# Splitting the dense loads and stores into half blocks and interleaving them with the window loads on the sync queue

A Trainium2 kernel in raw Bass, reviewed for correctness before it was run.

## The reference

~~~python
import numpy as np
import jax
import jax.numpy as jnp
def _softmax(x, axis=-1):
    return jax.nn.softmax(x, axis=axis)
def _gelu(x):
    return jax.nn.gelu(x, approximate=True)
def _silu(x):
    return jax.nn.silu(x)
def _sigmoid(x):
    return jax.nn.sigmoid(x)
def _layernorm(x, axis=-1, eps=1e-05):
    m = jnp.mean(x, axis=axis, keepdims=True)
    v = jnp.var(x, axis=axis, keepdims=True)
    return (x - m) / jnp.sqrt(v + eps)
def _scatter_add(tgt, idx, src, axis=0):
    return tgt.at[idx].add(src)
def _segment_sum(src, seg, n):
    return jax.ops.segment_sum(src, seg, n)
kernel_name = 'mk_gnn_preln_d2_gnn_r64_59b6d0'
def setup_inputs(seed: int=0):
    np.random.seed(seed)
    _w = jnp.asarray
    def _rec_inputs():
        import jax
        import jax.numpy as jnp
        _gk = jax.random.key(seed)
        x = -0.000202 + 1 * jax.random.normal(jax.random.fold_in(_gk, 1), (100000, 64), jnp.float32)
        src = jax.random.randint(jax.random.fold_in(_gk, 2), (50000,), 0, 100000, jnp.int32)
        dst = jax.random.randint(jax.random.fold_in(_gk, 3), (50000,), 0, 100000, jnp.int32)
        _o = jnp.argsort(dst, stable=True)
        src = src[_o]
        dst = dst[_o]
        edge_attr_32 = -5.16925e-05 + 1.00005 * jax.random.normal(jax.random.fold_in(_gk, 13), (50000, 32), jnp.float32)
        return (x, src, dst, edge_attr_32)
    x, src, dst, edge_attr_32 = _rec_inputs()
    def _L0_gnn_setup():
        import jax, jax.numpy as jnp
        import numpy as np
        N_NODES = 100000
        N_EDGES = 50000
        EDGE_OUT = 32
        HID = 128
        NODE_OUT = 64
        N_GRAPHS = 16
        key = jax.random.key(seed)
        ks = jax.random.split(key, 9)
        x = jax.random.normal(ks[0], (N_NODES, 64), dtype=jnp.float32)
        edge_index = jax.random.randint(ks[1], (2, N_EDGES), 0, N_NODES, dtype=jnp.int64)
        edge_attr = jax.random.normal(ks[2], (N_EDGES, EDGE_OUT), dtype=jnp.float32)
        u = jax.random.normal(ks[3], (N_GRAPHS, 1), dtype=jnp.float32)
        batch = jnp.sort(jax.random.randint(ks[4], (N_NODES,), 0, N_GRAPHS, dtype=jnp.int64))
        d_in = 3 * EDGE_OUT + 1
        W1 = jax.random.normal(ks[5], (d_in, HID), dtype=jnp.float32) / np.sqrt(d_in)
        b1 = jnp.zeros((HID,), dtype=jnp.float32)
        W2 = jax.random.normal(ks[6], (HID, NODE_OUT), dtype=jnp.float32) / np.sqrt(HID)
        b2 = jnp.zeros((NODE_OUT,), dtype=jnp.float32)
        return {'x': x, 'edge_index': edge_index, 'edge_attr': edge_attr, 'u': u, 'batch': batch, 'W1': W1, 'b1': b1, 'W2': W2, 'b2': b2}
    _L0_gnn_all = _L0_gnn_setup()
    _L0_gnn_in = {k: v for k, v in _L0_gnn_all.items() if k in ('u', 'W1', 'b1', 'W2', 'b2')}
    del _L0_gnn_all
    def _L1_gnn_setup():
        import jax, jax.numpy as jnp
        import numpy as np
        N_NODES = 100000
        key = jax.random.key(seed)
        k1, k2, k3, k4, k5 = jax.random.split(key, 5)
        feat = jax.random.normal(k1, (N_NODES, 64), dtype=jnp.float32)
        W = jax.random.normal(k2, (64, 64), dtype=jnp.float32) * 0.125
        b = jax.random.normal(k3, (64,), dtype=jnp.float32) * 0.01
        E = 25000
        src = jax.random.randint(k4, (E,), 0, N_NODES, dtype=jnp.int32)
        dst = jax.random.randint(k5, (E,), 0, N_NODES, dtype=jnp.int32)
        return {'feat': feat, 'W': W, 'b': b, 'src': src, 'dst': dst}
    _L1_gnn_all = _L1_gnn_setup()
    _L1_gnn_in = {k: v for k, v in _L1_gnn_all.items() if k in ('W', 'b')}
    del _L1_gnn_all
    return {'x': x, 'src': src, 'dst': dst, 'edge_attr_32': edge_attr_32, 'L0_gnn_u': _L0_gnn_in['u'], 'L0_gnn_W1': _L0_gnn_in['W1'], 'L0_gnn_b1': _L0_gnn_in['b1'], 'L0_gnn_W2': _L0_gnn_in['W2'], 'L0_gnn_b2': _L0_gnn_in['b2'], 'L1_gnn_W': _L1_gnn_in['W'], 'L1_gnn_b': _L1_gnn_in['b']}
def reference(x, src, dst, edge_attr_32, L0_gnn_u, L0_gnn_W1, L0_gnn_b1, L0_gnn_W2, L0_gnn_b2, L1_gnn_W, L1_gnn_b):
    import jax
    import jax.numpy as jnp
    def _L0_gnn_ref(x, edge_index, edge_attr, u, batch, W1, b1, W2, b2):
        import jax, jax.numpy as jnp
        import numpy as np
        N_NODES = 100000
        N_EDGES = 50000
        EDGE_OUT = 32
        HID = 128
        NODE_OUT = 64
        N_GRAPHS = 16
        N = x.shape[0]
        row = edge_index[0]
        seg_sum = jax.ops.segment_sum(edge_attr, row, num_segments=N)
        seg_max = jax.ops.segment_max(edge_attr, row, num_segments=N)
        cnt = jax.ops.segment_sum(jnp.ones((edge_attr.shape[0], 1), edge_attr.dtype), row, num_segments=N)
        seg_mean = seg_sum / jnp.maximum(cnt, 1.0)
        seg_max = jnp.where(cnt > 0, seg_max, 0.0)
        h = jnp.concatenate([seg_sum, seg_max, seg_mean, u[batch]], axis=1)
        h = jax.nn.relu(h @ W1 + b1)
        return h @ W2 + b2
    def _L1_gnn_ref(feat, W, b, src, dst):
        import jax, jax.numpy as jnp
        import numpy as np
        N_NODES = 100000
        agg = jax.ops.segment_sum(feat[src], dst, num_segments=feat.shape[0])
        h = agg @ W.T + b
        return jax.nn.relu(h)
    edge_index = jnp.stack([src, dst])
    batch0 = jnp.zeros((100000,), jnp.int32)
    h = jnp.maximum(_layernorm(x, axis=-1), 0.0)
    x = x + _L0_gnn_ref(h, edge_index, edge_attr_32, L0_gnn_u, batch0, L0_gnn_W1, L0_gnn_b1, L0_gnn_W2, L0_gnn_b2)
    h = jnp.maximum(_layernorm(x, axis=-1), 0.0)
    x = x + _L1_gnn_ref(h, L1_gnn_W, L1_gnn_b, src, dst)
    return x
_drawn_inputs = setup_inputs
def setup_inputs(seed=0):
    import zlib
    import numpy as np
    out = dict(_drawn_inputs(seed))
    spreads = {'L0_gnn_b1': (0.0, 0.1), 'L0_gnn_b2': (0.0, 0.1)}
    factors = {'L1_gnn_b': 8.0}
    for name, (base, spread) in spreads.items():
        noise = np.random.default_rng([zlib.crc32(name.encode()), seed]).standard_normal(out[name].shape)
        drawn = base * np.exp(spread * noise) if base else spread * noise
        out[name] = jnp.asarray(drawn.astype(out[name].dtype))
    for name, factor in factors.items():
        out[name] = (out[name] * factor).astype(out[name].dtype)
    return out
~~~

## The kernel before

This version passed the check below.

Parts that the change does not touch are left out, as marked.

~~~python
from contextlib import ExitStack
import concourse.bass as bass
from concourse import mybir
F32 = mybir.dt.float32
I32 = mybir.dt.int32
U32 = mybir.dt.uint32
BF16 = mybir.dt.bfloat16
F16 = mybir.dt.float16
ALU = mybir.AluOpType
ACT = mybir.ActivationFunctionType
AX = mybir.AxisListType
P = 128
N = 100000
E = 50000
FE = 32
D = 64
HID = 128
EPS = 1e-5
COLS = 512
POS = P * COLS
BT = 4
BLK = BT * P
BLOCKS = -(-E // BLK)
PAIRS = BLOCKS // 2
STEP = 1024
UNIT = 128
PER = 8
WP = 112
CONST = (126, 127)
AHEAD = 2
REC = 66
KEY = 64
GROUPS = 800
SPAN = 12
LAST = BLOCKS * PER
PAD = GROUPS * UNIT
DUMMY = STEP
ROWS = BLOCKS * STEP + DUMMY
HALF_E = E // 2
LOW = 15
SPLIT = 507 * P
LOW_TOP = SPLIT + 255
HIGH_ADD = 2 ** 16 + 256 - SPLIT
BIG = 3.4028e38
XRING = 8
HRING = 2
SP_LOADS = (6, 4)
RRING = 4
WRING = 4
ORING = 3
SRC_REC, SRC_WIN, SRC_HOT, SRC_EXP, SRC_ADD, SRC_PUT = 1, 4, 6, 7, 8, 10
DST_TAKE, DST_CONV, DST_REC, DST_WIN, DST_HOT, DST_EXP, DST_ADD, DST_PUT = 1, 2, 3, 7, 9, 10, 11, 13
# ... lines 53 to 58 left out
def build(nc, x, src, dst, edge_attr, u, W1, b1, W2, b2, W, b, out):
    T = nc.dram_tensor("node_table", [ROWS, D], F32).ap()
    rows_src = nc.dram_tensor("rows_src", [3, POS], F32).ap()
    rows_dst = nc.dram_tensor("rows_dst", [1, POS], F32).ap()
    recs = [nc.dram_tensor(f"records{s}", [(BLOCKS + 1) * BLK, REC], F32).ap() for s in range(2)]
    with ExitStack() as ctx:
        def sb(name, shape, dt=F32):
            return ctx.enter_context(nc.sbuf_tensor(name, shape, dt))
        def ps(name, shape):
            return ctx.enter_context(nc.psum_tensor(name, shape, F32))
        def sem(name):
            return ctx.enter_context(nc.semaphore(name))
        def several(name, k):
            return [sem(f"{name}_{b_}") for b_ in range(k)]
        def two(name):
            return several(name, 2)
        ident = sb("ident", [P, P])
# ... lines 76 to 218 left out
        s_tail = sem("tail_filled")
        s_tt = two("to_turn")
        s_pt = two("pe_turned")
        s_pw = sem("pe_weights")
        s_flip = sem("flips_counted")
        s_keys = sem("keys_made")
        s_gi = sem("gather_indices_ready")
        s_col = sem("sorted_columns_copied")
        s_row = sem("rows_ready")
        s_rw = sem("rows_written")
        s_wts = sem("weights_ready")
        pool_blocks = sem("pool_blocks")
        pe_blocks = sem("pe_blocks")
        sp_steps = sem("sp_steps")
        s_r0 = sem("r0_ready")
        s_preset = sem("windows_preset")
        s_preset1 = sem("dst_onehots_preset")
        s_start = sem("src_starts_ready")
        gathered = several("gathered", XRING)
        rows_in = two("rows_in")
        scaled, turned, scanned, feats_ok = sem("scaled"), sem("turned"), sem("scanned"), sem("feats_ok")
        z_ok, hid_ok, m_ok = sem("z_ok"), sem("hid_ok"), sem("m_ok")
        copied = sem("records_copied")
        rec_out = several("rec_out", RRING)
        win_in = several("win_in", WRING)
        rel_ok, hot_ok, expanded, added = sem("rel_ok"), sem("hot_ok"), sem("expanded"), sem("added")
        d_in = [two(f"dense_in{s}") for s in range(2)]
        d_out = [several(f"dense_out{s}", ORING) for s in range(2)]
        stat_ok, var_ok, sd_ok, rstd_ok = sem("stat_ok"), sem("var_ok"), sem("sd_ok"), sem("rstd_ok")
        h_ok, ht_ok, hts_ok = sem("h_ok"), sem("ht_ok"), sem("hts_ok")
        g_dense_in, g_dense_ok, g_dense_out = two("g_dense_in"), two("g_dense_ok"), two("g_dense_out")
        g_row_in, g_row_ok, g_sent = two("g_row_in"), two("g_row_ok"), two("g_sent")
        g_pad, g_dst_in, g_rows_stored = sem("g_pad"), sem("g_dst_in"), sem("g_rows_stored")
        g_edge, g_source, g_x = sem("g_edge"), sem("g_source"), sem("g_x")
        g_stat, g_var, g_sd, g_rstd = sem("g_stat"), sem("g_var"), sem("g_sd"), sem("g_rstd")
        g_norm, g_h, g_ht, g_c = sem("g_norm"), sem("g_h"), sem("g_ht"), sem("g_c")
        g_agg, g_carry, g_y, g_rec, g_stored = sem("g_agg"), sem("g_carry"), sem("g_y"), sem("g_rec"), sem("g_stored")
        turn_from, moves = [], 9 * 10 // 2
        for k in range(10, 17):
            turn_from.append(moves % 2)
            moves += 1 + (k - 9)
            turn_from.append(moves % 2)
            moves += 9
        key_tiles = [kb, ka]
        sorted_in, spare = key_tiles[moves % 2], key_tiles[1 - moves % 2]
        block = ctx.enter_context(nc.Block())
        def as_row(c):
            return c.rearrange("(a n) -> a n", a=1)
        def as_rows(c):
            return c.rearrange("(p j) -> p j", j=COLS)
        def win_count(k):
            return sum(16 * PER for j in range(k % WRING, k + 1, WRING))
        def delta(k):
            side, n = divmod(k, BLOCKS)
            return p_d[side][n % len(p_d[side])][:, 0:BT * D].rearrange("p (t d) -> p t d", d=D)
        def rows_of(table, side, k):
            at = table[STEP * 2 * k:STEP * (2 * k + 2), :]
            if side == 0:
                return at.rearrange("(b p t) d -> p b (t d)", b=2, p=P)
            return at.rearrange("(s p) d -> p s d", p=P)
        def looped_rows(table, m):
            return table[bass.ds(STEP * m, STEP), :].rearrange("(q p t) d -> p q (t d)", p=P, t=2)
        def buf_rows(tile, b_=0):
            return tile[:, b_, :].rearrange("p (q r) -> p q r", q=4)
        def pair_rows(tile, side):
            if side == 0:
                return tile[:, :, :]
            return tile[:, :, :].rearrange("p b (s d) -> p (b s) d", d=D)
        left = N - (BLOCKS - 1) * STEP - 512
        def rec_rows(side, n):
            return recs[side][BLK * n:BLK * (n + 1), :].rearrange("(p t) r -> p (t r)", t=BT)
        @block.sync
        def _(sp):
            sp.wait_ge(s_pad, 1)
            full = HALF_E // COLS
            for h in range(2):
                sp.dma_start(node_i[64 * h:64 * h + full, :],
                             as_rows(src[h * HALF_E:h * HALF_E + full * COLS])).then_inc(s_src, 16)
                sp.dma_start(node_i[64 * h + full:64 * h + full + 1, 0:HALF_E - full * COLS],
                             as_row(src[h * HALF_E + full * COLS:(h + 1) * HALF_E])).then_inc(s_src, 16)
            for to, of in ((0, 0), (1, 2), (2, 1)):
                sp.dma_start(w1_s[FE * to:FE * (to + 1), :], W1[FE * of:FE * (of + 1), :]).then_inc(s_w, 16)
            sp.dma_start(w1u[:, :], W1[96, :].rearrange("(p a) -> p a", a=1)).then_inc(s_w, 16)
            sp.dma_start(b1_s[:, :], b1.rearrange("(p a) -> p a", a=1)).then_inc(s_w, 16)
            sp.dma_start(u_s[:, :], u[0:1, 0].partition_broadcast(P)).then_inc(s_w, 16)
            sp.dma_start(w2_s[:, :], W2).then_inc(s_w, 16)
            sp.dma_start(b2_bc[:, :], b2.partition_broadcast(P)).then_inc(s_w, 16)
            sp.dma_start(w_s[:, 0:D], W).then_inc(s_w, 16)
            sp.dma_start(w_s[:, D:2 * D], W).then_inc(s_w, 16)
            sp.dma_start(b_bc[:, :], b.partition_broadcast(P)).then_inc(s_w, 16)
            sp.dma_start(wb_s[D:D + 1, :], as_row(b)).then_inc(s_w, 16)
            sp.wait_ge(s_dpad, 1)
            full = E // COLS
            for t, a in ((dn_i, dst), (ds_i, src)):
                sp.dma_start(t[0:full, :], as_rows(a[0:full * COLS])).then_inc(s_dstl, 16)
                sp.dma_start(t[full:full + 1, 0:E - full * COLS], as_row(a[full * COLS:E])).then_inc(s_dstl, 16)
            sp.dma_start(pair[0:full - 1, :], as_rows(dst[COLS - 1:COLS - 1 + (full - 1) * COLS])[:, 0:2]).then_inc(s_dstl, 16)
            sp.dma_start(pair[full - 1:full, :], as_row(dst[full * COLS - 1:full * COLS + 1])).then_inc(s_dstl, 16)
            sp.wait_ge(s_const, 1)
            for s in range(2):
                sp.dma_start(recs[s][BLOCKS * BLK:, :].rearrange("(p t) r -> p (t r)", t=BT), pad_rec[:, 0:BT * REC]).then_inc(s_tail, 16)
            for t in (T, out):
                sp.dma_start(t[BLOCKS * STEP:ROWS, :].rearrange("(p c) d -> p (c d)", p=P), pad_rec[:, :]).then_inc(s_tail, 16)
            def store_row(r, tile, nth):
                sp.wait_ge(s_row, nth)
                sp.dma_start(as_rows(rows_src[r]), tile[:, :]).then_inc(s_rw, 16)
            store_row(0, tm, 1)
            store_row(2, td, 2)
            store_row(1, hb, 3)
            sp.wait_ge(s_rw, 48)
            def windows(side, m):
                g = BLOCKS * side + m
                starts = start_row[side][0:1, PER * m:PER * m + SP_LOADS[side]]
                _, at = nc.values_load_multi_w_load_instructions(starts, engines=[mybir.EngineType.SP], min_val=0, max_val=E,
                                                                 skip_runtime_bounds_check_because="each start is a count of rows, lowered to its limit on the chip")
                for n in range(AHEAD + 1) if m == 0 else [min(m + AHEAD, BLOCKS - 1)]:
                    stored = BLOCKS * side + n
                    sp.wait_ge(rec_out[stored % RRING], 16 * (stored // RRING + 1))
                if g >= WRING:
                    sp.wait_ge(expanded, g - WRING + 1)
                for q in range(SP_LOADS[side]):
                    sp.dma_start(win[g % WRING][0:WP, q, :], recs[side][bass.ds(at[q], WP), :]).then_inc(win_in[g % WRING], 16)
            def load_dense(side, k, table):
                if k >= 2 or side == 1:
                    sp.wait_ge(added, BLOCKS * side + max(2 * k - 2, 0))
                if side == 0 and k == PAIRS - 1:
                    sp.dma_start(din[k % 2][:, 0, :], x[STEP * 2 * k:STEP * (2 * k + 1), :].rearrange("(p t) d -> p (t d)", p=P)).then_inc(d_in[side][k % 2], 16)
                    sp.dma_start(din[k % 2][0:(N - STEP * (2 * k + 1)) // 8, 1, :], x[STEP * (2 * k + 1):N, :].rearrange("(p t) d -> p (t d)", t=8)).then_inc(d_in[side][k % 2], 16)
                else:
                    sp.dma_start(pair_rows(din[k % 2], side), rows_of(table, side, k)).then_inc(d_in[side][k % 2], 16)
            def store_dense(side, k, table):
                sp.wait_ge(added, BLOCKS * side + 2 * k + 2)
                sp.dma_start(rows_of(table, side, k), pair_rows(dout[k % ORING], side)).then_inc(d_out[side][k % ORING], 16)
            for k in range(2):
                sp.dma_start(c_rows[k][:, :], rows_src[:, 2 * BLK * k:2 * BLK * (k + 1)].unsqueeze(1).to_broadcast([3, FE, 2 * BLK])).then_inc(rows_in[k], 16)
            for n in range(BLOCKS + SRC_PUT + 2):
                if n == SRC_WIN:
                    sp.wait_ge(s_preset, WRING)
                    sp.wait_ge(s_tail, 64)
                    sp.wait_ge(s_start, 1)
                if (n - SRC_HOT) % 2 == 0 and valid(n - SRC_HOT):
                    load_dense(0, (n - SRC_HOT) // 2, x)
                if valid(n - SRC_WIN):
                    windows(0, n - SRC_WIN)
                if (n - SRC_PUT) % 2 == 0 and valid(n - SRC_PUT):
                    store_dense(0, (n - SRC_PUT) // 2, T)
            for b_ in range(ORING):
                sp.wait_ge(d_out[0][b_], 16 * ((PAIRS - 1 - b_) // ORING + 1))
            sp.sem_inc(table_ok, 1)
            sp.wait_ge(s_fast, 1)
            with sp.If(sp.value_load(fast[0:1, 0:1], min_val=0, max_val=1)):
                for n in range(BLOCKS + DST_PUT + 2):
                    if valid(n - DST_WIN):
                        windows(1, n - DST_WIN)
                    if (n - DST_HOT) % 2 == 0 and valid(n - DST_HOT):
                        load_dense(1, (n - DST_HOT) // 2, T)
                    if (n - DST_PUT) % 2 == 0 and valid(n - DST_PUT):
                        store_dense(1, (n - DST_PUT) // 2, out)
                for b_ in range(ORING):
                    sp.wait_ge(d_out[1][b_], 16 * ((PAIRS - 1 - b_) // ORING + 1))
            with sp.Else():
                def dense(side, table, to):
                    def step(n):
                        if table is x and isinstance(n, int):
                            sp.dma_start(buf_rows(din[0])[:, 0:2],
                                         x[N - left - 512:N - left, :].rearrange("(q p t) d -> p q (t d)", q=2, t=2)).then_inc(g_dense_in[side], 16)
                            sp.dma_start(buf_rows(din[0])[0:left // 2, 2], x[N - left:N, :].rearrange("(p t) d -> p (t d)", t=2)).then_inc(g_dense_in[side], 16)
                        else:
                            sp.dma_start(buf_rows(din[0]), looped_rows(table, n)).then_inc(g_dense_in[side], 16)
                        sp.wait_ge(g_dense_ok[side], n + 1)
                        sp.dma_start(looped_rows(to, n), buf_rows(dout[0])).then_inc(g_dense_out[side], 16)
                        sp.wait_ge(g_dense_out[side], 16 * (n + 1))
                        sp.sem_inc(sp_steps, 1)
                    with nc.sync.Fori(0, BLOCKS - 1) as n:
                        step(n)
                    step(BLOCKS - 1)
                def load_records(side):
                    with nc.sync.Fori(0, BLOCKS) as n:
                        sp.dma_start(rec[0][:, :, 0:D], recs[side][bass.ds(BLK * n, BLK), 0:D].rearrange("(p t) d -> p t d", t=BT)).then_inc(g_row_in[side], 16)
                        sp.wait_ge(g_sent[side], 16 * BT * (n + 1))
                        sp.sem_inc(sp_steps, 1)
                for slot in range(RRING):
                    sp.wait_ge(rec_out[slot], 16 * ((BLOCKS - 1 - slot) // RRING + 1))
                dense(0, x, T)
                load_records(0)
# ... lines 404 to 414 left out
                with nc.sync.Fori(0, BLOCKS) as n:
                    sp.dma_start(c_rows[0][0:D, 0:BLK], rows_dst[0, bass.ds(BLK * n, BLK)].partition_broadcast(D)).then_inc(g_c, 16)
                    sp.wait_ge(g_rec, n + 1)
                    sp.dma_start(recs[1][bass.ds(BLK * n, BLK), 0:D].rearrange("(p t) d -> p t d", t=BT), whole[:, :, :]).then_inc(g_stored, 16)
                    sp.wait_ge(g_stored, 16 * (n + 1))
                    sp.sem_inc(sp_steps, 1)
                load_records(1)
        @block.gpsimd
        def _(pool):
# ... lines 424 to 439 left out
            pool.wait_ge(s_numbers, 1)
            g.iota(limit_i[:, :], [[BLK, GROUPS // PER], [0, PER]], base=(AHEAD + 1) * BLK - 2 * WP, channel_multiplier=0).then_inc(s_numbers, 1)
            pool.wait_ge(s_numbers, 2)
            pool.wait_ge(s_keys, 1)
# ... lines 444 to 467 left out
            def gather_attr(n):
                if n >= XRING:
                    pool.wait_ge(turned, n - XRING + 1)
                for t in range(BT):
                    g.indirect_dma_start(
                        out=xa[n % XRING][:, t, 0:FE], out_offset=None, in_=edge_attr,
                        in_offset=bass.IndirectOffsetOnAxis(ap=gi[0][:, BT * n + t:BT * n + t + 1], axis=0)).then_inc(gathered[n % XRING], 16)
            def gather_x(n):
                k = BLOCKS + n
# ... lines 477 to 480 left out
                for t in range(BT):
                    g.indirect_dma_start(
                        out=xa[k % XRING][:, t, :], out_offset=None, in_=T,
                        in_offset=bass.IndirectOffsetOnAxis(ap=gi[1][:, BT * n + t:BT * n + t + 1], axis=0)).then_inc(gathered[k % XRING], 16)
            pool.wait_ge(s_gi, 1)
            for n in range(BLOCKS):
                gather_attr(n)
            for b_ in range(XRING):
                pool.wait_ge(gathered[b_], 16 * BT * len(range(b_, BLOCKS, XRING)))
            pool.wait_ge(s_base, 2)
            for r, t in enumerate(hot1):
                g.tensor_copy(t[96:P, :, :], ident[96:P, CONST[1]:CONST[1] + 1].unsqueeze(2).to_broadcast([P - 96, PER, UNIT])).then_inc(s_preset1, 1)
                pool.wait_ge(s_preset1, r + 1)
            pool.wait_ge(s_fast, 1)
# ... lines 495 to 499 left out
            with pool.Else():
                def scatter(side, table):
                    with g.Fori(0, BLOCKS) as n:
                        pool.wait_ge(g_row_ok[side], n + 1)
# ... lines 504 to 510 left out
                with g.Fori(0, BLOCKS) as n:
                    pool.wait_ge(g_edge, n + 1)
                    pool.sem_inc(pool_blocks, 1)
                    for t in range(BT):
                        g.indirect_dma_start(
                            out=source_i[:, t:t + 1], out_offset=None, in_=src.rearrange("(e a) -> e a", a=1),
                            in_offset=bass.IndirectOffsetOnAxis(ap=stage_i[:, t:t + 1], axis=0)).then_inc(g_source, 16)
                    pool.wait_ge(g_source, 16 * BT * (n + 1))
                    pool.sem_inc(pool_blocks, 1)
                    for t in range(BT):
                        g.indirect_dma_start(
                            out=xa[0][:, t, :], out_offset=None, in_=T,
                            in_offset=bass.IndirectOffsetOnAxis(ap=source_i[:, t:t + 1], axis=0)).then_inc(g_x, 16)
                scatter(1, out)
        @block.scalar
        def _(act):
# ... lines 527 to 568 left out
            for r, t in enumerate(win):
                s.copy(t[96:P, :, 0:D], added_rows[96:P, :].unsqueeze(1).to_broadcast([P - 96, PER, D])).then_inc(s_preset, 1)
                act.wait_ge(s_preset, r + 1)
            def scale_attr(n):
# ... lines 573 to 577 left out
            def upper_windows(side, m):
# ... lines 579 to 582 left out
                for n in range(AHEAD + 1) if m == 0 else [min(m + AHEAD, BLOCKS - 1)]:
                    stored = BLOCKS * side + n
                    act.wait_ge(rec_out[stored % RRING], 16 * (stored // RRING + 1))
                if g >= WRING:
                    act.wait_ge(expanded, g - WRING + 1)
                for q in range(PER - SP_LOADS[side]):
                    s.dma_start(win[g % WRING][0:WP, SP_LOADS[side] + q, :], recs[side][bass.ds(at[q], WP), :]).then_inc(win_in[g % WRING], 16)
            def load_rows(k):
                act.wait_ge(feats_ok, 2 * k - 2)
# ... lines 592 to 598 left out
            def record(side, n):
                k = BLOCKS * side + n
                act.wait_ge(m_ok, k + 1)
                if k >= RRING:
                    act.wait_ge(rec_out[k % RRING], 16 * (k // RRING))
                s.copy(rec[k % RRING][:, :, KEY], rn[side][:, BT * n:BT * (n + 1)])
                s.copy(rec[k % RRING][:, :, 0:D], delta(k)).then_inc(copied, 1)
            def store_rec(side, n):
                k = BLOCKS * side + n
                act.wait_ge(copied, k + 1)
                s.dma_start(rec_rows(side, n), rec[k % RRING][:, :, :].rearrange("p t r -> p (t r)")).then_inc(rec_out[k % RRING], 16)
            def from_columns(to, of):
                return s.copy(to[:, :].rearrange("c (n t) -> c t n", t=BT), of[:, :].rearrange("c (t n) -> c t n", n=P))
            act.wait_ge(s_pt[0], 15)
# ... lines 613 to 674 left out
        def _(dve):
# ... lines 676 to 692 left out
            def row_of_empty():
                dve.wait_ge(s_w, 192)
                link(v.scalar_tensor_tensor(bias_z[:, :], w1u[:, :], u_s[:, 0:1], b1_s[:, :], ALU.mult, ALU.add))
                v.tensor_scalar(r0[:, :], bias_z[:, :].to_broadcast([P, P]), 0.0, None, ALU.max).then_inc(s_r0, 1)
                v.tensor_scalar(relub[:, :], b_bc[:, :], 0.0, None, ALU.max)
            def weights_turned():
# ... lines 699 to 704 left out
            def positions():
# ... lines 706 to 708 left out
                link(v.tensor_scalar(next_pos[:, :], pos_f[:, :], 1.0, None, ALU.add))
            def three_parts(row, at):
                link(v.tensor_copy(part_b[0][:, :], row[:, :]))
                link(v.tensor_tensor(part_f[0][:, :], row[:, :], part_b[0][:, :], ALU.subtract))
# ... lines 713 to 744 left out
            def group_starts():
                last = LAST
                dve.wait_ge(s_near, 2)
                v.tensor_tensor(start_row[0][:, :], start_f[:, :], limit[:, :], ALU.min).then_inc(s_start, 1)
                link(v.tensor_tensor(over2[:, :], start_f[:, :], limit[:, :], ALU.is_gt))
                link(v.tensor_tensor(over[:, 0:last], start_f[:, 1:last + 1], start_f[:, 0:last], ALU.subtract))
# ... lines 751 to 753 left out
            def beside_turn(t):
# ... lines 755 to 776 left out
                elif t == 11:
                    positions()
            def permute(tile, up, down):
                v.tensor_scalar(tm[:, :].bitcast(I32), tile[:, :], 2 ** down - 1, up, ALU.bitwise_and, ALU.logical_shift_left)
                link(v.tensor_scalar(td[:, :].bitcast(I32), tile[:, :], down, 2 ** up - 1, ALU.logical_shift_right, ALU.bitwise_and))
                link(v.scalar_tensor_tensor(tile[:, :], tile[:, :], -1024, tm[:, :].bitcast(I32), ALU.bitwise_and, ALU.bitwise_or))
                link(v.tensor_tensor(tile[:, :], tile[:, :], td[:, :].bitcast(I32), ALU.bitwise_or))
            def encode():
# ... lines 785 to 789 left out
                link(v.tensor_scalar(kb[:, :], ka[:, :], psign[:, :], None, ALU.mult))
            def pairs(tile, d):
                w = tile[:, :].rearrange("p (n t d) -> p n t d", t=2, d=d)
                return w[:, :, 0, :], w[:, :, 1, :]
            def mirror(tile, m):
                w = tile[:, :].rearrange("p (n m) -> p n m", m=m)
                return w[:, :, 0:m // 2], w[:, :, m // 2:m][:, :, ::-1]
            def sort(to_turn, turned_by, beside=lambda t: None):
# ... lines 798 to 801 left out
                def finish(ins, last):
                    if last:
                        ins.then_inc(to_turn, 1)
                    else:
                        link(ins)
                def exchange(view, arg, of=None, last=False):
                    lo, hi = view(keys[0] if of is None else of, arg)
                    to_lo, to_hi = view(keys[1], arg)
# ... lines 810 to 814 left out
                    keys.reverse()
                def exchange_halves(d, of=None, half_of=None, last=False, turned_next=False):
                    lo, hi = pairs(keys[0] if of is None else of, d)
                    to_lo, to_hi = pairs(keys[1], d)
# ... lines 819 to 865 left out
                assert keys[0] is sorted_in and half[0] is half_a
            def to_columns(tile, turned_):
                return v.tensor_copy(tile[:, :].rearrange("c (n t) -> c t n", t=BT),
                                     turned_[:, :].rearrange("c (t n) -> c t n", n=P))
            def decode(side):
                link(v.tensor_scalar(srcs_i[:, :], sorted_in[:, :].bitcast(I32), 2 ** LOW - 1, None, ALU.bitwise_and))
                link(v.scalar_tensor_tensor(gidx_f[:, :], half_a[:, :], float(HALF_E), srcs_i[:, :], ALU.mult, ALU.add))
                v.tensor_scalar(gidx_f[:, :], gidx_f[:, :], float(E - 1), None, ALU.min).then_inc(s_tt[side], 1)
                link(v.tensor_scalar(node_i[:, :].bitcast(U32), sorted_in[:, :].bitcast(U32), LOW, None, ALU.logical_shift_right))
                v.tensor_scalar(nodef[:, :], node_i[:, :], -1.0, float(LOW_TOP), ALU.mult, ALU.add)
# ... lines 876 to 883 left out
            def prepare(side, ka, kb):
# ... lines 885 to 889 left out
                if side == 0:
# ... lines 891 to 897 left out
                    v.tensor_tensor_scan(pmax[0:1, 1:P + 1], row_f[0:1, 0:P], row_f[0:1, 0:P], 0.0,
                                         ALU.max, ALU.max).then_inc(s_tt[side], 1)
                v.tensor_tensor(ends[:, 0:COLS - 1], nodef[:, 0:COLS - 1], nodef[:, 1:COLS], ALU.not_equal)
                link(v.tensor_tensor(ends[:, COLS - 1:COLS], nodef[:, COLS - 1:COLS], side_in[:, 1:2], ALU.not_equal))
                if side == 0:
                    dve.wait_ge(s_pt[side], 18)
                    link(v.tensor_copy(carry_p[:, :], p_u[:, 256:257]))
                    link(v.tensor_tensor_scan(ka[:, :], kb[:, :], kb[:, :], carry_p[:, 0:1], ALU.max, ALU.max))
                    link(v.scalar_tensor_tensor(kb[:, :], ka[:, :], -1.0, next_pos[:, :], ALU.mult, ALU.add))
                    v.reciprocal(ha[:, :], kb[:, :]).then_inc(s_tt[side], 1)
# ... lines 908 to 928 left out
            def scans(n):
# ... lines 930 to 934 left out
                if n >= 2:
                    dve.wait_ge(z_ok, n - 1)
                f, c, at = feats[n % 2], c_rows[n // 2 % 2], BLK * (n % 2)
                first = carry[:, 0:1] if n == 0 else feats[(n - 1) % 2][:, BLK - 1:BLK]
                v.tensor_tensor_scan(f[0:64, :], c[0:64, at:at + BLK], p_g[n % 2][0:64, :], first[0:64],
                                     ALU.mult, ALU.add)
                v.tensor_tensor_scan(f[64:96, :], c[64:96, at:at + BLK], p_g[n % 2][0:32, :], first[64:96],
                                     ALU.min, ALU.max).then_inc(feats_ok, 1)
            def relative(side, m):
                k = BLOCKS * side + m
                dve.wait_ge(win_in[k % WRING], win_count(k))
                v.tensor_tensor(rel[k % 2][0:WP, :], win[k % WRING][0:WP, :, KEY], base_f[0:WP, PER * m:PER * (m + 1)],
                                ALU.subtract).then_inc(rel_ok, 1)
            def onehots(side, m):
                k = BLOCKS * side + m
                if m >= HRING:
                    dve.wait_ge(expanded, k - HRING + 1)
                elif side == 1:
                    dve.wait_ge(s_preset1, HRING)
                dve.wait_ge(rel_ok, k + 1)
                near = rel[k % 2][0:WP, :]
                v.tensor_tensor(hots[side][m % HRING][0:WP, :, :], nodes[0:WP, 0:UNIT].unsqueeze(1).to_broadcast([WP, PER, UNIT]),
                                near.unsqueeze(2).to_broadcast([WP, PER, UNIT]), ALU.is_equal).then_inc(hot_ok, 1)
            def add_dense(side, m):
                k, pair_, b_ = BLOCKS * side + m, m // 2, m % 2
                dve.wait_ge(expanded, k + 1)
                if b_ == 0:
                    dve.wait_ge(d_in[side][pair_ % 2], 16 * (pair_ // 2 + 1) + (16 if side == 0 and pair_ == PAIRS - 1 else 0))
                    if pair_ >= ORING:
                        dve.wait_ge(d_out[side][pair_ % ORING], 16 * (pair_ // ORING))
                to = p_e[side][m % len(p_e[side])]
                if side == 0:
                    ins = v.tensor_tensor(dout[pair_ % ORING][:, b_, :], to[:, :], din[pair_ % 2][:, b_, :], ALU.add)
                else:
                    ins = v.scalar_tensor_tensor(dout[pair_ % ORING][:, b_, :], to[:, :], 0.0, din[pair_ % 2][:, b_, :], ALU.max, ALU.add)
                ins.then_inc(added, 1)
            dve.wait_ge(s_cast, 2)
            dve.wait_ge(s_near, 1)
            link(v.tensor_copy(nodes, node_of[:, :]))
            for n in range(BLOCKS + SRC_ADD):
                if valid(n):
                    scans(n)
                if valid(n - SRC_ADD):
                    add_dense(0, n - SRC_ADD)
                if valid(n - SRC_HOT):
                    relative(0, n - SRC_HOT)
                    onehots(0, n - SRC_HOT)
                if n == 0:
                    dst_group_starts()
                if n == 1:
                    rows_above()
                if n == 3:
                    group_starts()
                    v.reduce_sum(wrong1[:, :], wrong[:, :], AX.X).then_inc(s_wrong, 1)
# ... lines 989 to 993 left out
            links = step[0]
            with dve.If(dve.value_load(fast[0:1, 0:1], min_val=0, max_val=1)):
                def moments(n):
                    k = BLOCKS + n
# ... lines 998 to 1015 left out
                for n in range(BLOCKS + DST_ADD):
                    if valid(n):
                        moments(n)
                    if valid(n - DST_HOT):
                        relative(1, n - DST_HOT)
                    if valid(n - DST_HOT):
                        onehots(1, n - DST_HOT)
                    if valid(n):
                        normalize(n)
                    if valid(n - DST_ADD):
                        add_dense(1, n - DST_ADD)
            with dve.Else():
                step[0] = links
                dve.wait_ge(s_col, 2)
                def dense(side, row):
                    def step(n, parts=1):
                        dve.wait_ge(g_dense_in[side], 16 * (n + parts))
                        v.tensor_tensor(dout[0][:, 0, :].rearrange("p (q d) -> p q d", d=D),
                                        din[0][:, 0, :].rearrange("p (q d) -> p q d", d=D),
                                        row[:, :].unsqueeze(1).to_broadcast([P, 2 * BT, D]), ALU.add).then_inc(g_dense_ok[side], 1)
# ... lines 1036 to 1040 left out
                def stage_rows(side):
                    with v.Fori(0, BLOCKS) as n:
                        dve.wait_ge(g_row_in[side], 16 * (n + 1))
                        v.tensor_copy(whole[:, :, :], rec[0][:, :, 0:D])
                        v.tensor_copy(stage_i[:, :], sx[:, bass.ds(BT * n, BT)]).then_inc(g_row_ok[side], 1)
                        dve.wait_ge(g_sent[side], 16 * BT * (n + 1))
                        v.tensor_copy(rowmax[:, :], eps_t[:, :])
# ... lines 1048 to 1060 left out
                with v.Fori(0, BLOCKS) as n:
                    v.tensor_copy(stage_i[:, :], gi[1][:, bass.ds(BT * n, BT)]).then_inc(g_edge, 1)
                    dve.wait_ge(g_x, 16 * BT * (n + 1))
                    for t in range(BT):
# ... lines 1065 to 1083 left out
                    v.scalar_tensor_tensor(whole[:, :, :], p_m[0][:, 0:BT * D].rearrange("p (t d) -> p t d", d=D), 0.0,
                                           relub[:, :].unsqueeze(1).to_broadcast([P, BT, D]),
                                           ALU.max, ALU.subtract).then_inc(g_rec, 1)
                    dve.wait_ge(g_stored, 16 * (n + 1))
                    v.tensor_copy(rowmax[:, :], eps_t[:, :])
# ... lines 1089 to 1092 left out
        def _(pe):
            mm = nc.tensor.matmul
            tr = nc.tensor.transpose
            pe.wait_ge(s_const, 1)
            def turn(to, of):
                for q in range(BT):
                    last = tr(to[:, q * P:(q + 1) * P], of[:, q * P:(q + 1) * P], ident[:, :])
                return last
            def turn_columns(to, of):
                for t in range(BT):
                    last = tr(to[:, t * P:(t + 1) * P], of[:, t::BT], ident[:, :])
# ... lines 1104 to 1169 left out
            def expand(side, m):
# ... lines 1171 to 1173 left out
                if side == 1 or m >= 2:
                    pe.wait_ge(added, max(k - len(ring) + 1, BLOCKS * side))
                stream(to, BLK)
                pe.wait_ge(hot_ok, k + 1)
                for s in range(PER):
                    last = mm(to[:, D * s:D * (s + 1)], hots[side][m % HRING][:, s, :], win[k % WRING][:, s, 0:D], start=True, stop=True)
                last.then_inc(expanded, 1)
            def stream(bank, width):
                mm(bank[:, 0:width], one[:, :], one[:, :].unsqueeze(1).to_broadcast([P, width // P, P]), start=True, stop=True)
# ... lines 1183 to 1198 left out
            with pe.If(pe.value_load(fast[0:1, 0:1], min_val=0, max_val=1)):
# ... lines 1200 to 1206 left out
                def conv(n):
                    k = BLOCKS + n
                    pe.wait_ge(hts_ok, n + 1)
                    pe.wait_ge(copied, max(k - 1, BLOCKS))
                    for h in range(2):
                        last = mm(p_d[1][n % 2][:, P * h:P * (h + 1)], agg[n % 2][:, P * h:P * (h + 1)], wd[:, :, :].rearrange("p t d -> p (t d)"),
                                  start=True, stop=True)
                    last.then_inc(m_ok, 1)
                for n in range(BLOCKS + DST_EXP):
                    if valid(n - DST_EXP):
                        expand(1, n - DST_EXP)
                    if valid(n - DST_EXP) and valid(n - DST_EXP + 1):
                        pe.wait_ge(added, max(BLOCKS + n - DST_EXP + 1 - len(p_e[1]) + 1, BLOCKS))
                        stream(p_e[1][(n - DST_EXP + 1) % len(p_e[1])], BLK // 2)
                    if valid(n - DST_CONV):
# ... lines 1222 to 1240 left out
_INS = ['x', 'src', 'dst', 'edge_attr_32', 'L0_gnn_u', 'L0_gnn_W1', 'L0_gnn_b1', 'L0_gnn_W2', 'L0_gnn_b2',
        'L1_gnn_W', 'L1_gnn_b']
def kernel(**inputs):
# ... lines 1244 to 1249 left out
    for name in _INS:
        a = _np.ascontiguousarray(inputs[name])
        arrays[f"in_{name}_dram"] = a
        args.append(nc.dram_tensor(f"in_{name}_dram", a.shape, _mybir.dt.from_np(a.dtype), kind="ExternalInput").ap())
    args.append(nc.dram_tensor("out_dram", (ROWS, D), _mybir.dt.float32, kind="ExternalOutput").ap())
# ... lines 1255 to 1258 left out
~~~

## The change

The sync queue used to move the dense rows in pairs of blocks, in one large transfer each way, either before or after a burst of window loads. This version moves half a block at a time and slots the halves in among the window loads of the same turn, so small window reads no longer queue behind a large transfer. Load semaphores become one per block slot (four per side) and store semaphores one per output slot (six per side). The vector engine now waits per block instead of per pair.

~~~diff
--- before.py
+++ after.py
@@ -241,10 +241,10 @@
         copied = sem("records_copied")
         rec_out = several("rec_out", RRING)
         win_in = several("win_in", WRING)
         rel_ok, hot_ok, expanded, added = sem("rel_ok"), sem("hot_ok"), sem("expanded"), sem("added")
-        d_in = [two(f"dense_in{s}") for s in range(2)]
-        d_out = [several(f"dense_out{s}", ORING) for s in range(2)]
+        d_in = [several(f"dense_in{s}", 4) for s in range(2)]
+        d_out = [several(f"dense_out{s}", 2 * ORING) for s in range(2)]
         stat_ok, var_ok, sd_ok, rstd_ok = sem("stat_ok"), sem("var_ok"), sem("sd_ok"), sem("rstd_ok")
         h_ok, ht_ok, hts_ok = sem("h_ok"), sem("ht_ok"), sem("hts_ok")
         g_dense_in, g_dense_ok, g_dense_out = two("g_dense_in"), two("g_dense_ok"), two("g_dense_out")
         g_row_in, g_row_ok, g_sent = two("g_row_in"), two("g_row_ok"), two("g_sent")
@@ -270,21 +270,19 @@
             return sum(16 * PER for j in range(k % WRING, k + 1, WRING))
         def delta(k):
             side, n = divmod(k, BLOCKS)
             return p_d[side][n % len(p_d[side])][:, 0:BT * D].rearrange("p (t d) -> p t d", d=D)
-        def rows_of(table, side, k):
-            at = table[STEP * 2 * k:STEP * (2 * k + 2), :]
+        def half_rows(table, side, m, h):
+            at = table[STEP * m:STEP * (m + 1), :]
             if side == 0:
-                return at.rearrange("(b p t) d -> p b (t d)", b=2, p=P)
-            return at.rearrange("(s p) d -> p s d", p=P)
+                return at.rearrange("(p t) d -> p t d", p=P)[:, 4 * h:4 * h + 4, :]
+            return at.rearrange("(s p) d -> p s d", p=P)[:, 4 * h:4 * h + 4, :]
+        def half_block(ring, m, h):
+            return ring[m // 2 % len(ring)][:, m % 2, 256 * h:256 * h + 256].rearrange("p (s d) -> p s d", d=D)
         def looped_rows(table, m):
             return table[bass.ds(STEP * m, STEP), :].rearrange("(q p t) d -> p q (t d)", p=P, t=2)
         def buf_rows(tile, b_=0):
             return tile[:, b_, :].rearrange("p (q r) -> p q r", q=4)
-        def pair_rows(tile, side):
-            if side == 0:
-                return tile[:, :, :]
-            return tile[:, :, :].rearrange("p b (s d) -> p (b s) d", d=D)
         left = N - (BLOCKS - 1) * STEP - 512
         def rec_rows(side, n):
             return recs[side][BLK * n:BLK * (n + 1), :].rearrange("(p t) r -> p (t r)", t=BT)
         @block.sync
@@ -325,58 +323,57 @@
             store_row(0, tm, 1)
             store_row(2, td, 2)
             store_row(1, hb, 3)
             sp.wait_ge(s_rw, 48)
-            def windows(side, m):
+            def load_half(side, m, h):
+                if m >= 4 or side == 1:
+                    sp.wait_ge(added, BLOCKS * side + max(m - 3, 0))
+                if side == 0 and m == BLOCKS - 1:
+                    sp.dma_start(half_block(din, m, h)[0:(N - STEP * m) // 8, :, :],
+                                 x[STEP * m:N, :].rearrange("(p t) d -> p t d", t=8)[:, 4 * h:4 * h + 4, :]).then_inc(d_in[side][m % 4], 16)
+                else:
+                    sp.dma_start(half_block(din, m, h), half_rows((x, T)[side], side, m, h)).then_inc(d_in[side][m % 4], 16)
+            def store_half(side, m, h):
+                sp.wait_ge(added, BLOCKS * side + m + 1)
+                sp.dma_start(half_rows((T, out)[side], side, m, h), half_block(dout, m, h)).then_inc(d_out[side][m % (2 * ORING)], 16)
+            def turn(side, n):
+                m, asked, summed = ((n - SRC_WIN, n - SRC_HOT, n - SRC_PUT + 1), (n - DST_WIN, n - DST_HOT, n - DST_PUT + 1))[side]
                 g = BLOCKS * side + m
-                starts = start_row[side][0:1, PER * m:PER * m + SP_LOADS[side]]
-                _, at = nc.values_load_multi_w_load_instructions(starts, engines=[mybir.EngineType.SP], min_val=0, max_val=E,
-                                                                 skip_runtime_bounds_check_because="each start is a count of rows, lowered to its limit on the chip")
-                for n in range(AHEAD + 1) if m == 0 else [min(m + AHEAD, BLOCKS - 1)]:
-                    stored = BLOCKS * side + n
-                    sp.wait_ge(rec_out[stored % RRING], 16 * (stored // RRING + 1))
-                if g >= WRING:
-                    sp.wait_ge(expanded, g - WRING + 1)
+                if valid(m):
+                    starts = start_row[side][0:1, PER * m:PER * m + SP_LOADS[side]]
+                    _, at = nc.values_load_multi_w_load_instructions(starts, engines=[mybir.EngineType.SP], min_val=0, max_val=E,
+                                                                     skip_runtime_bounds_check_because="each start is a count of rows, lowered to its limit on the chip")
+                    for j in range(AHEAD + 1) if m == 0 else [min(m + AHEAD, BLOCKS - 1)]:
+                        stored = BLOCKS * side + j
+                        sp.wait_ge(rec_out[stored % RRING], 16 * (stored // RRING + 1))
+                    if g >= WRING:
+                        sp.wait_ge(expanded, g - WRING + 1)
                 for q in range(SP_LOADS[side]):
-                    sp.dma_start(win[g % WRING][0:WP, q, :], recs[side][bass.ds(at[q], WP), :]).then_inc(win_in[g % WRING], 16)
-            def load_dense(side, k, table):
-                if k >= 2 or side == 1:
-                    sp.wait_ge(added, BLOCKS * side + max(2 * k - 2, 0))
-                if side == 0 and k == PAIRS - 1:
-                    sp.dma_start(din[k % 2][:, 0, :], x[STEP * 2 * k:STEP * (2 * k + 1), :].rearrange("(p t) d -> p (t d)", p=P)).then_inc(d_in[side][k % 2], 16)
-                    sp.dma_start(din[k % 2][0:(N - STEP * (2 * k + 1)) // 8, 1, :], x[STEP * (2 * k + 1):N, :].rearrange("(p t) d -> p (t d)", t=8)).then_inc(d_in[side][k % 2], 16)
-                else:
-                    sp.dma_start(pair_rows(din[k % 2], side), rows_of(table, side, k)).then_inc(d_in[side][k % 2], 16)
-            def store_dense(side, k, table):
-                sp.wait_ge(added, BLOCKS * side + 2 * k + 2)
-                sp.dma_start(rows_of(table, side, k), pair_rows(dout[k % ORING], side)).then_inc(d_out[side][k % ORING], 16)
+                    if valid(m):
+                        sp.dma_start(win[g % WRING][0:WP, q, :], recs[side][bass.ds(at[q], WP), :]).then_inc(win_in[g % WRING], 16)
+                    if q in (1, 4) if side == 0 else q in (0, 2):
+                        if valid(asked):
+                            load_half(side, asked, q // 3 if side == 0 else q // 2)
+                    elif q in (2, 5) if side == 0 else q in (1, 3):
+                        if valid(summed):
+                            store_half(side, summed, q // 3 if side == 0 else q // 2)
             for k in range(2):
                 sp.dma_start(c_rows[k][:, :], rows_src[:, 2 * BLK * k:2 * BLK * (k + 1)].unsqueeze(1).to_broadcast([3, FE, 2 * BLK])).then_inc(rows_in[k], 16)
             for n in range(BLOCKS + SRC_PUT + 2):
                 if n == SRC_WIN:
                     sp.wait_ge(s_preset, WRING)
                     sp.wait_ge(s_tail, 64)
                     sp.wait_ge(s_start, 1)
-                if (n - SRC_HOT) % 2 == 0 and valid(n - SRC_HOT):
-                    load_dense(0, (n - SRC_HOT) // 2, x)
-                if valid(n - SRC_WIN):
-                    windows(0, n - SRC_WIN)
-                if (n - SRC_PUT) % 2 == 0 and valid(n - SRC_PUT):
-                    store_dense(0, (n - SRC_PUT) // 2, T)
-            for b_ in range(ORING):
-                sp.wait_ge(d_out[0][b_], 16 * ((PAIRS - 1 - b_) // ORING + 1))
+                turn(0, n)
+            for b_ in range(2 * ORING):
+                sp.wait_ge(d_out[0][b_], 32 * len(range(b_, BLOCKS, 2 * ORING)))
             sp.sem_inc(table_ok, 1)
             sp.wait_ge(s_fast, 1)
             with sp.If(sp.value_load(fast[0:1, 0:1], min_val=0, max_val=1)):
                 for n in range(BLOCKS + DST_PUT + 2):
-                    if valid(n - DST_WIN):
-                        windows(1, n - DST_WIN)
-                    if (n - DST_HOT) % 2 == 0 and valid(n - DST_HOT):
-                        load_dense(1, (n - DST_HOT) // 2, T)
-                    if (n - DST_PUT) % 2 == 0 and valid(n - DST_PUT):
-                        store_dense(1, (n - DST_PUT) // 2, out)
-                for b_ in range(ORING):
-                    sp.wait_ge(d_out[1][b_], 16 * ((PAIRS - 1 - b_) // ORING + 1))
+                    turn(1, n)
+                for b_ in range(2 * ORING):
+                    sp.wait_ge(d_out[1][b_], 32 * len(range(b_, BLOCKS, 2 * ORING)))
             with sp.Else():
                 def dense(side, table, to):
                     def step(n):
                         if table is x and isinstance(n, int):
@@ -957,12 +954,11 @@
                                 near.unsqueeze(2).to_broadcast([WP, PER, UNIT]), ALU.is_equal).then_inc(hot_ok, 1)
             def add_dense(side, m):
                 k, pair_, b_ = BLOCKS * side + m, m // 2, m % 2
                 dve.wait_ge(expanded, k + 1)
-                if b_ == 0:
-                    dve.wait_ge(d_in[side][pair_ % 2], 16 * (pair_ // 2 + 1) + (16 if side == 0 and pair_ == PAIRS - 1 else 0))
-                    if pair_ >= ORING:
-                        dve.wait_ge(d_out[side][pair_ % ORING], 16 * (pair_ // ORING))
+                dve.wait_ge(d_in[side][m % 4], 32 * (m // 4 + 1))
+                if m >= 2 * ORING:
+                    dve.wait_ge(d_out[side][m % (2 * ORING)], 32 * (m // (2 * ORING)))
                 to = p_e[side][m % len(p_e[side])]
                 if side == 0:
                     ins = v.tensor_tensor(dout[pair_ % ORING][:, b_, :], to[:, :], din[pair_ % 2][:, b_, :], ALU.add)
                 else:
~~~

## The check

The check is the build for the chip, then a run in the instruction-level simulator with its race detector on. The run must end, and the outputs must be finite and agree with the reference within bounds. The ways it can end:

A. it passes
B. a data race: two accesses to the same memory (SBUF, PSUM or DRAM) that nothing orders, a PSUM bank conflict among them
C. a semaphore race: a wait that different increments can meet, or an increment or clear that is not ordered with a wait and can change what the wait sees
D. deadlock or hang: instructions wait on each other for ever, whether the build finds the cycle, the simulator stops, or the run times out
E. NaN or inf turns up in an output or on the way
F. wrong values: finite, but they differ from the reference by more than the check allows
G. a read of memory that was never written or still holds another tile's data, or an access out of bounds
H. the build refuses the kernel: no space, an operand or instruction that the hardware rules do not allow, or a check of the builder such as low-precision accumulation
I. the chip stops the program with an error

## The review, before the run

Sizes: `BLOCKS` is 98. `din` gives four block slots, since `m // 2 % 2` with `m % 2` is `m mod 4`. `dout` gives six, since `m // 2 % 3` with `m % 2` is `m mod 6`. The new semaphores are indexed by the same two residues. `two("...")` and `several("...", ORING)` grow by ten semaphores in all. The visible ones then total about 108, so a few dozen hidden ones likely still leave room under the 256 on the core, of which some are reserved.

**`din` reuse.** Block m overwrites block m-4. `load_half` waits `added >= BLOCKS * side + max(m - 3, 0)`, which says block m-4 has been added. Side 1 blocks 0 to 3 wait for all 98 side-0 sums. Safe.

**`d_in` counts.** Two halves at 16 give 32 per block, and `add_dense` waits `32 * (m // 4 + 1)`. Block m+4 cannot be issued until block m is summed, so no later increment can fill the wait. The last side-0 block (m = 97, slot 1) is the 25th on its semaphore: 800 on both sides. The old extra 16 for the split pair is rightly gone.

**`dout` reuse.** `store_half` waits `added >= ... + m + 1`. The vector engine waits `d_out[m % 6] >= 32 * (m // 6)` before overwriting, which is every earlier store of that slot. The final drain, `32 * len(range(b_, BLOCKS, 6))`, counts all of them before `table_ok`, so side 1 still starts on a complete `T`.

**Slots within a turn.** For side 0, q runs 0 to 5. Loads fall at 1 and 4 (`q // 3` = 0, 1) and stores at 2 and 5 (0, 1). For side 1, q runs 0 to 3. Loads fall at 0 and 2 (`q // 2` = 0, 1) and stores at 1 and 3 (0, 1). Each half is issued once. The q loop lies outside the first `if valid(m)`, so dense work continues after the last window, and `at` is used only under the second `if valid(m)`. The last store is at turn 106 of 0 to 109 on side 0, and at 109 of 0 to 112 on side 1.

**Deadlock.** On side 0 at turn n, the queue holds windows up to n-5 in full and loads up to n-7. It waits for block n-8 to be expanded, and for block n-9 to be added before the store at q=2. That sum is at vector iteration n-1. It needs the load from turn n-3 and, through `relative(n-8)`, the window from turn n-4. The `dout` slot needs the store of block n-15, from turn n-6. Everything needed was issued in an earlier turn. On side 1 the store waits for block n-12, also summed at iteration n-1, with its load at turn n-3 and latest window n-10 from turn n-3. No cycle.

**Layouts.** Side 0 maps row `STEP*m + 8p + t`, and side 1 row `STEP*m + 128s + p`. Both equal the former pair mappings. `half_block` gives [128, 4, 64] on both ends. The tail is 672 rows, so 84 partitions, and `[:, 4 * h:4 * h + 4, :]` matches. Partitions 84 to 127 of that slot still hold block 93, so nothing unwritten is read; their sums go to rows past N, as before.

**Windows.** The `rec_out` and `expanded` waits still precede the first window DMA of the block, and `win_in` still gets eight increments of 16.

**Least trusted place.** The two side-0 stores of one block are in flight together and interleave in `T`: half 0 takes rows 8p to 8p+3 and half 1 rows 8p+4 to 8p+7. They are byte-disjoint, so there is no real race; only a detector using bounding ranges in DRAM would object. In SBUF the sum writes `dout[..][:, 1, :]` while block 0 of the same tile is being stored. Those columns are disjoint, like the already accepted concurrent `win[..][0:WP, q, :]` loads.

Numerics are untouched. Hidden lines could still use a removed helper, but the shown users are all converted.

Chances: A 83, B 6, C 2, D 3, E 0.5, F 1.5, G 1.5, H 2, I 0.5.

Forecast: A

## The result

The version passed the check. It also gave the right result on a Trainium2 chip.

## Why

The transfers became smaller and the waits moved from pairs to blocks, and every buffer slot kept an owner at each step. `BLOCKS` is 98.

**`din`.** `ring[m // 2 % len(ring)][:, m % 2, ...]` gives four block slots, and block m reuses the slot of block m - 4. `load_half` waits `sp.wait_ge(added, BLOCKS * side + max(m - 3, 0))`, which means block m - 4 has been summed. On side 1 the first four blocks wait for all 98 side-0 sums.

**`d_in`.** There is one semaphore per slot, and each block gives it 2 × 16. The wait is `32 * (m // 4 + 1)`. Block m + 4 cannot be issued before block m is summed, so a later load cannot fill the count early. Block 97 on side 0 is the 25th on its semaphore: 800 given, 800 awaited.
- Keeping the old extra 16 for the tail would have asked for 816 and hung (not run).
- Keeping two semaphores, indexed by `m % 2`, would have let block m + 2 count toward block m, because its load waits only for block m - 2 (not run).

**`dout`.** There are six slots and six semaphores. The vector engine waits `d_out[side][m % (2 * ORING)]` for `32 * (m // (2 * ORING))`, which is both halves of every earlier store of the same side from that slot. Side 1 has no such wait for its first six blocks. There the order comes from the sync queue: it drains `32 * len(range(b_, BLOCKS, 2 * ORING))` on every side-0 slot before it issues any side-1 load. `add_dense` on side 1 waits for that load. The drain counts 17, 17, 16, 16, 16 and 16 blocks, 98 in all.

**Each half once.** On side 0 the loads fall at q = 1 and 4 and the stores at q = 2 and 5, with `q // 3` giving 0 and 1. On side 1 `q // 2` does the same for 0, 2 and 1, 3. With `q // 3` on side 1 too, q = 0 and 2 would both load half 0, and half 1 would keep old data (not run).

**Work after the last window.** On side 0 the last window is in turn 101, but blocks 96 and 97 are loaded in turns 102 and 103 and block 97 is stored in turn 106. The q loop stands outside the first `if valid(m)`, so this still happens. Inside it, the vector engine would wait for ever for block 96's load (not run).

**No cycle.** A store now waits in the middle of a window burst. In side-0 turn n it waits for block n - 9, which the vector engine sums in its iteration n - 1. Before that sum the engine's latest window read is `relative` of block n - 8, whose window went out in turn n - 4. The load went out in turn n - 3, and the slot's earlier store, of block n - 15, in turn n - 6. On side 1 the store's block n - 12 needs at most turn n - 3. In both cases the sync queue has already issued what the sum needs from it.

**Layout.** Side 0 keeps row 8p + t and side 1 row 128s + p within each block. The tail of 672 rows fills 84 partitions. The rest of that slot still holds block 93, so nothing unwritten is read.

The evidence does not show which branch of `fast` the inputs took. No run with a wait left out is shown, so the margin of each wait is argued from the code. Whether the change made the kernel faster is not shown either.

## On a chip

The chip run gave the right result, so little stays open for these inputs. The two halves of a block are separate DMAs whose completion order the queue does not fix: by the Trainium skill's page on DMA bandwidth and descriptors, only the full increment shows that the data has landed. The waits on `d_in` and `d_out` here ask for the full 32 per block before a `din` slot is read or a `dout` slot is written again, which rests on the code.

## The review in hindsight

The forecast was right. The deciding steps were the counts per slot, "800 on both sides" for the tail and the per-slot waits on `d_out`, and the turn-by-turn argument that "Everything needed was issued in an earlier turn". The second mattered most, because the store's wait now sits between two window loads.

One step was thin. For `dout` the review concluded that "side 1 still starts on a complete `T`", which covers the table but not the reuse of the buffer. `add_dense` on side 1 skips the `d_out` wait while m is below 6. What closes this is the sync queue's drain, which comes before any side-1 load is issued, together with the wait on `d_in[1]`.

The place called least trusted, two interleaved half stores into one block of `T`, was reasoned as byte-disjoint, and the race detector raised nothing.

## What to carry to other kernels

When one transfer is split, index the semaphores by the buffer slot, recount the increments per slot including the tail, and check that the next transfer into a slot cannot be issued before the current one is consumed. When a wait moves into the middle of another burst, write down the turn in which everything it needs was issued. Check that split work still runs after the loop it was folded into has no work of its own, and that a buffer shared by two phases is drained between them.
